# A change to a kernel

A Trainium2 kernel in raw Bass. Each change is traced through the code before it is run; then its result is given, and at the end why.

## The inputs

From the reference program:

~~~python
kernel_name = 'mk_decoder_postln_d2_seqx_r8_4d0361'
~~~

The reference program's inputs, by name, type and shape:

~~~text
x: float32 [4, 256, 128]
ctx_1024: float32 [4, 256, 128]
L0_attn_Wq: float32 [128, 1024]
L0_attn_bq: float32 [1024]
L0_attn_Wk: float32 [128, 1024]
L0_attn_bk: float32 [1024]
L0_attn_Wv: float32 [128, 1024]
L0_attn_bv: float32 [1024]
L0_attn_Wo: float32 [1024, 128]
L0_attn_bo: float32 [128]
L0_xattn_Wq: float32 [128, 1024]
L0_xattn_Wkv: float32 [128, 2048]
L0_xattn_Wo: float32 [1024, 128]
L0_xattn_null_kv: float32 [2, 64]
L0_xattn_q_scale: float32 [64]
L0_xattn_k_scale: float32 [64]
L0_xattn_ln_in_g: float32 [128]
L0_xattn_ln_in_b: float32 [128]
L0_xattn_ln_ctx_g: float32 [128]
L0_xattn_ln_ctx_b: float32 [128]
L0_xattn_ln_out_g: float32 [128]
L0_xattn_ln_out_b: float32 [128]
L0_ffn_ln1_g: float32 [128]
L0_ffn_ln1_b: float32 [128]
L0_ffn_ln2_g: float32 [128]
L0_ffn_ln2_b: float32 [128]
L0_ffn_Wq: float32 [128, 128]
L0_ffn_bq: float32 [128]
L0_ffn_Wk: float32 [128, 128]
L0_ffn_bk: float32 [128]
L0_ffn_Wv: float32 [128, 128]
L0_ffn_bv: float32 [128]
L0_ffn_Wp: float32 [128, 128]
L0_ffn_bp: float32 [128]
L0_ffn_gate_W: float32 [128, 8]
L0_ffn_gate_b: float32 [8]
L0_ffn_exp_W1: float32 [8, 128, 512]
L0_ffn_exp_b1: float32 [8, 512]
L0_ffn_exp_W2: float32 [8, 512, 128]
L0_ffn_exp_b2: float32 [8, 128]
L1_attn_Wq: float32 [128, 128]
L1_attn_bq: float32 [128]
L1_attn_Wk: float32 [128, 128]
L1_attn_bk: float32 [128]
L1_attn_Wv: float32 [128, 128]
L1_attn_bv: float32 [128]
L1_ffn_w1_w: float32 [512, 128]
L1_ffn_w1_s: float32 [512]
L1_ffn_w2_w: float32 [512, 128]
L1_ffn_w2_s: float32 [512]
L1_ffn_h1_w: float32 [512, 512]
L1_ffn_h1_s: float32 [512]
L1_ffn_h2_w: float32 [512, 512]
L1_ffn_h2_s: float32 [512]
L1_ffn_w3_w: float32 [128, 512]
L1_ffn_w3_s: float32 [128]
~~~

## The kernel

This version passes the check below. Parts that the changes do not touch are left out, as marked.

~~~python
from contextlib import ExitStack
import concourse.bass as bass
from concourse import mybir
F32 = mybir.dt.float32
BF16 = mybir.dt.bfloat16
I32 = mybir.dt.int32
U32 = mybir.dt.uint32
ALU = mybir.AluOpType
ACT = mybir.ActivationFunctionType
AX = mybir.AxisListType
B, S, D = 4, 256, 128
P = 128
NC = B * S // P
CB = S // P
H, A = 16, 64
# ... lines 16 to 22 stand in the diff
NORM_EPS = 1e-12
MASKED = 1e30
# ... lines 25 to 38 left out
        self.eng, self.sem, self.n = eng, sem, 0
# ... lines 40 to 47 left out
    def step(self, ins):
        self.done(ins)
        self.eng.wait_ge(self.sem, self.n)
def decoder(nc, t):
    ctx = ExitStack()
    with ctx:
        def sb(name, shape, dt=F32):
            return ctx.enter_context(nc.sbuf_tensor(name, shape, dt))
        def sem(name):
            return ctx.enter_context(nc.semaphore(name))
        RING = 4
        ring = ctx.enter_context(nc.psum_tensor("ring", [P, RING, 512], F32))
        ptb = ctx.enter_context(nc.psum_tensor("ptb", [P, CB, 512], F32))
        obank = ctx.enter_context(nc.psum_tensor("obank", [P, 512], F32))
        misc = ctx.enter_context(nc.psum_tensor("misc", [P, 512], F32))
        x_res = sb("x_res", [P, NC, D])
        ctx_tok = sb("ctx_tok", [P, NC, D])
        cols = sb("cols", [P, NCOLS])
        rows = sb("rows", [P, NROWS])
        ident = sb("ident", [P, P])
# ... lines 68 to 74 stand in the diff
        def col(name, i=0, lo=0, hi=P):
            o = COLS[name][0] + i
            return cols[lo:hi, o:o + 1]
# ... lines 78 to 82 left out
        st = sb("st", [P, NC, 6])
# ... lines 84 to 95 stand in the diff
            lo, n = taken[0], 1
            for d in shape[1:]:
                n *= d
            taken[0] += n
            assert taken[0] <= ARENA
            names = "abcd"[:len(shape) - 1]
            return arena[0:shape[0], lo:lo + n].rearrange(f"p ({' '.join(names)}) -> p {' '.join(names)}",
                                                          **dict(zip(names, shape[1:])))
# ... lines 104 to 130 left out
        loadN = sem("loadN")
# ... lines 132 to 188 left out
        misc_done, misc_free = sem("misc_done"), sem("misc_free")
# ... lines 190 to 211 left out
        G = 4
        NG = H // G
        NGR = B * NG
        CT = 1
# ... lines 216 to 221 left out
        loadE = [sem(f"loadE{e}") for e in range(E)]
        taken[0] = 0
# ... lines 224 to 230 left out
        nmax, nrs = take([P, NGR, 8]), take([P, NGR, 8])
# ... lines 232 to 251 stand in the diff
            s0 = NG * b
            late = int(b < B - 1)
# ... lines 254 to 258 left out
        for b in range(B):
# ... lines 260 to 267 stand in the diff
              "c_var", "c_rstd", "c_xhat", "c_dve_steps", "c_pool_steps"])
        ring_at, misc_at = {}, {}
# ... lines 270 to 276 left out
        for s in range(STEPS):
# ... lines 278 to 286 left out
            if s - C_AT >= FIRST:
# ... lines 288 to 318 stand in the diff
                n = {"proj": HT, "gate1": HB, "fin": 2, "ln_f": 2, "le_f": 2}.get(name, 1)
# ... lines 320 to 322 left out
        fill, n = {}, 0
# ... lines 324 to 327 left out
        def ln_chunks(f):
            kind, hf, i = f
            return range(HT * hf + 2 * i, HT * hf + 2 * i + 2) if kind[2:] == "_f" else range(HT * hf, HT * hf + HT)
# ... lines 331 to 346 stand in the diff
                t_ring_at[kind, u, i] = len(t_ring_at)
        def xbank(f):
            return (obank, misc)[x_at[f] % 2]
        taken[0] = 0
# ... lines 351 to 353 left out
        sc = take([P, NT, CB * H])
        smax, ssum = take([P, B, CB * H]), take([P, B, CB * H])
# ... lines 356 to 366 stand in the diff
                sp.dma_start(xTa[:, 0:S], t["xT"][0]).then_inc(load_first, 16)
                sp.dma_start(A_wq[:, 0:2 * P], t["A_wq"][:, 0:2 * P]).then_inc(load_first, 16)
                sp.dma_start(A_wv[:, :], t["A_wv"]).then_inc(loadW["A_wv"], 16)
# ... lines 370 to 373 left out
                sp.dma_start(ctx_tok[:, :, :], t["ctx"].rearrange("(j p) d -> p j d", p=P)).then_inc(loadA, 16)
                sp.dma_start(rows[:, :], t["rows"].partition_broadcast(P)).then_inc(loadA, 16)
                sp.dma_start(B_wo[:, :, :], t["B_wo"].rearrange("(a p) d -> p a d", p=P)).then_inc(loadW["B_wo"], 16)
# ... lines 377 to 392 stand in the diff
                        sp.wait_ge(t_hat, hat_at["ln_f", hf, i] + 2)
                        sp.dma_start(t["out"].rearrange("(j p) d -> p j d", p=P)[:, j:j + 2, :], x_res[:, j:j + 2, :]).then_inc(stored, 16)
                sp.wait_ge(stored, 64)
            @block.scalar
            def _(act):
# ... lines 398 to 402 left out
                def narrow_step(s):
# ... lines 404 to 437 left out
                    if CT < s <= NGR + CT:
                        g = s - CT - 1
                        act.wait_ge(c_o_done, g + 1)
                        if g >= 2:
                            act.wait_ge(misc_done, misc_at["tr", g - 2] + 1)
                        nc.scalar.copy(oT4[g % 2][:, :], obank[:, 0:S]).then_inc(c_o_free, 1)
                def tail_step(step):
# ... lines 445 to 451 stand in the diff
                            t0, t1 = [HB * k * (HB * k + 1) // 2 for k in (hf, hf + 1)]
                            nc.scalar.activation(sc[:, t0:t1, :], sc[:, t0:t1, :], ACT.Exp, scale=float(HD) ** -0.5).then_inc(d_exp, 1)
                        elif kind == "gate1":
                            act.wait_ge(x_done, x_at[f] + 1)
                            if hf:
                                act.wait_ge(x_done, x_at["gate2", 0, 0] + 1)
                            nc.scalar.activation(gl[i][:, :, :].rearrange("p c s -> p (c s)"), xbank(f)[:, :], ACT.Gelu_apprx_tanh)\
# ... lines 459 to 471 stand in the diff
                        nc.scalar.activation(f_a[:, u, i, :], ring[:, n % RING, :], ACT.Silu, scale=col("F_s1", i)).then_inc(silu_ready, 1)
                    elif kind in ("hid1", "hid2"):
                        n = t_ring_at[kind, u, i]
                        dst, s = (f_b, "F_h1") if kind == "hid1" else (f_a, "F_h2")
# ... lines 476 to 564 left out
            def _(pe):
# ... lines 566 to 574 left out
                def t_bank(key):
                    n = t_ring_at[key]
# ... lines 577 to 583 stand in the diff
                    if u == 0:
                        pe.wait_ge(c_ring_free, G * (g + 1))
# ... lines 586 to 599 left out
                def narrow_extra(e, s):
                    kind, b = e
                    if misc_at[e]:
# ... lines 603 to 609 stand in the diff
                    for c in range(CB):
# ... lines 611 to 626 left out
                        elif kind == "GATE":
# ... lines 628 to 633 stand in the diff
                        b, q = s // NG, s % NG
# ... lines 635 to 676 left out
                    if 0 <= s < NGR - 1:
                        mask(s + 1, 0)
# ... lines 679 to 684 stand in the diff
                        if f not in x_at:
                            continue
                        if x_at[f] >= 2:
                            pe.wait_ge(x_free, x_at[f] - 1)
                        else:
# ... lines 690 to 705 stand in the diff
                                ins = nc.tensor.transpose(bank[:, j * P:(j + 1) * P], x_res[:, HT * hf + j, :], ident[:, :])
# ... lines 707 to 718 left out
                        elif kind == "gate2":
                            pe.wait_ge(h_ready, HB * (hf + 1))
                            for k in range(HB):
                                for c in range(CB):
                                    for fc in range(CB):
                                        ins = nc.tensor.matmul(bank[:, (CB * k + c) * P:(CB * k + c + 1) * P], gl[k][:, fc, c * P:(c + 1) * P],
                                                               ctx_tok[:, CB * (HB * hf + k) + fc, :], start=fc == 0, stop=fc == CB - 1)
# ... lines 726 to 747 stand in the diff
                        if i == 0:
                            pe.wait_ge(x_free, x_at["T_e", hf, 0] + 1)
                        for w, weights in enumerate((F_w1, F_w2)):
                            nc.tensor.matmul(t_bank(("gated", hf, i, w)), weights[:, i * P:(i + 1) * P], xn_all[:, hf * 512:(hf + 1) * 512],
                                             start=True, stop=True).then_inc(t_ring_done, 1)
                    elif kind in ("hid1", "hid2"):
                        hf = u
                        w, src = (F_h1, f_a) if kind == "hid1" else (F_h2, f_b)
                        bank = t_bank((kind, hf, i))
# ... lines 757 to 762 left out
                    elif kind == "last":
                        hf = u
# ... lines 765 to 771 stand in the diff
                                if tc == 0:
                                    pe.wait_ge(t_ring_free, t_ring_at["hid2", hf, kc] + 1)
# ... lines 774 to 920 left out
            def _(dve):
# ... lines 922 to 929 left out
                def ln_begin(src):
# ... lines 931 to 936 left out
                    ins.then_inc(var_ready, 1)
# ... lines 938 to 964 stand in the diff
                    t_ch.step(ins)
# ... lines 966 to 1006 left out
                def narrow_step(s):
# ... lines 1008 to 1038 left out
                    for e in c_then[s]:
# ... lines 1040 to 1054 left out
                        elif kind == "X2":
                            nc.vector.tensor_scalar(xn_all[:, b * S:(b + 1) * S], misc[:, 0:S], col("C_ln2_g"), col("C_ln2_b"), ALU.mult,
                                                    ALU.add).then_inc(misc_free, 1)
# ... lines 1058 to 1063 stand in the diff
                        xh = x_res[:, HT * hf:HT * hf + HT, :]
                        if f in x_at:
                            if kind == "gate1":
                                dve.wait_ge(gl_ready, HB * hf + i + 1)
                            else:
# ... lines 1069 to 1079 stand in the diff
                                ins = nc.vector.tensor_tensor(qkv[:, j // CB, j % CB, :], bank[:, 0:3 * D], row("D_b"), ALU.add)
                            elif kind == "gate1":
                                g = gl[i][:, :, :].rearrange("p c s -> p (c s)")
                                ins = nc.vector.tensor_tensor(g, g, bank[:, :], ALU.mult)
                            ins.then_inc(x_free, 1)
# ... lines 1085 to 1094 stand in the diff
                            half_end(f)
                        elif kind == "fin":
                            js = slice(HT * hf + 2 * i, HT * hf + 2 * i + 2)
# ... lines 1098 to 1104 left out
                        elif kind == "mix":
# ... lines 1106 to 1119 stand in the diff
                        dve.wait_ge(t_ring_done, n + 1)
# ... lines 1121 to 1298 left out
            def _(pool):
# ... lines 1300 to 1317 left out
                ch.step(nc.gpsimd.affine_select(out=hmask[:, :], in_=hmask[:, :], compare_op=ALU.is_ge, fill=0.0,
                                                base=0, pattern=[[-HD, H]], channel_multiplier=1))
                ch.step(nc.gpsimd.affine_select(out=hmask[:, :], in_=hmask[:, :], compare_op=ALU.is_ge, fill=0.0,
                                                base=HD - 1, pattern=[[HD, H]], channel_multiplier=-1))
# ... lines 1322 to 1325 left out
                for k in (0, 2):
                    nc.gpsimd.affine_select(out=causal[:, k * P:(k + 1) * P], in_=causal[:, k * P:(k + 1) * P], compare_op=ALU.is_ge, fill=MASKED,
                                            base=0, pattern=[[-1, P]], channel_multiplier=1)
# ... lines 1329 to 1340 stand in the diff
                        b = (s + 1) // NG
                        pool.wait_ge(misc_free, misc_at["QK", b] + 1)
# ... lines 1343 to 1347 left out
                    for kind, b in c_then[s]:
                        if kind == "OUT":
# ... lines 1350 to 1357 stand in the diff
                            t_ch.step(nc.gpsimd.tensor_tensor(veps[:, j:j + n], mv[:, j:j + n, 1], const[:, 1, 0:n], ALU.add))
                            nc.gpsimd.tensor_tensor(rstd[:, j:j + n], veps[:, j:j + n], half[:, 0:n], ALU.pow).then_inc(t_rstd, 1)
# ... lines 1360 to 1408 left out
def layout(i):
# ... lines 1410 to 1419 left out
    for k in ("q", "k", "v"):
# ... lines 1421 to 1429 stand in the diff
        w = i[f"L1_ffn_{k}_w"].T
# ... lines 1431 to 1463 left out
~~~

## The check

Each version is built for the chip and then run in the instruction-level simulator with its race detector on. The run must end, and the outputs must be finite and agree with the reference within bounds. A version can fail by a data race, a semaphore race, a deadlock, NaN or inf, wrong values, a read of memory that it has not written, or a refusal by the build. The simulator fills memory that was never written with NaN and refuses most reads of bytes that still belong to an earlier tile.

## Change 1, to the kernel above

~~~diff
--- before.py
+++ after.py
@@ -16,7 +16,9 @@
 PAIRS = H // 2
 HD = D // H
 E, FF = 8, 4 * D
-FILL = [1, 1, 1, 1, 2, 3, 2]
+FILL = [0, 0, 0, 2, 2, 2, 2, 2]
+MORE, TILES, REGION = 7, 15, 512
+PACK = 2 * FF + FF // 128 + D
 ARENA = 40000
 FC = FF // P
 LN_EPS = 1e-5
@@ -68,7 +70,9 @@
         CONSTS = [-0.5, LN_EPS, float(A) ** 0.5, -float(A) ** 0.5]
         const = sb("const", [P, len(CONSTS), 64])
         C_wq, C_wk, C_wv, C_wp = [sb("C_w" + n, [P, D]) for n in "qkvp"]
-        M_gw, M_b2 = sb("M_gw", [P, E]), sb("M_b2", [E, D])
+        M_gw = sb("M_gw", [P, E])
+        tri, ones = sb("tri", [P, P], BF16), sb("ones", [P, P], BF16)
+        picked, zero = sb("picked", [P, NC, E], BF16), sb("zero", [P, D])
         hmask, gmask = sb("hmask", [P, H]), sb("gmask", [P, H // 4])
         causal, identb = sb("causal", [P, P + S], BF16), sb("identb", [P, P], BF16)
         half = const[:, 0, :]
@@ -84,12 +88,15 @@
         mv = sb("mv", [P, NC, 2])
         veps = sb("veps", [P, NC])
         rstd = sb("rstd", [P, NC])
+        xs_dram = [nc.dram_tensor("xs%d" % i, (E * REGION, D), F32, kind="Internal").ap() for i in range(2)]
+        ys_dram = [nc.dram_tensor("ys%d" % i, (E * REGION, D), F32, kind="Internal").ap() for i in range(2)]
         xn_all = sb("xn_all", [P, NC * P])
         hat = sb("hat", [P, NC, D])
         ys = [sb("y%d" % i, [P, CB, D]) for i in range(2)]
         y2, xhat = sb("y2", [P, CB, D]), sb("xhat", [P, CB, D])
         scrap = sb("scrap", [P, 1])
-        topi, iot, iof = sb("topi", [P, NC, E], U32), sb("iot", [P, E], I32), sb("iof", [P, E])
+        topi, iot, iof = sb("topi", [P, NC, E], U32), sb("iot", [P, 2 * E + 3 + 2 * MORE], I32), sb("iof", [P, 2 * E + 3 + 2 * MORE])
+        posi, listed = sb("posi", [P, NC, 2], I32), sb("listed", [P, 2, 2, MORE], I32)
         arena = sb("arena", [P, ARENA])
         taken = [0]
         def take(shape):
@@ -232,20 +239,26 @@
         x1 = take([P, 2, CB, D])
         lmv2, lve2, lrs2 = take([P, B, CB, 2]), take([P, B, CB]), take([P, B, CB])
         ARENA_TOP = taken[0]
-        M_w1, M_w2, M_b1 = take([P, E, FF]), take([P, E, FC, D]), take([P, E, FC])
+        M_st, M_dy = take([P, E, PACK]), [take([P, PACK]) for i in range(2)]
         ctxT, D_w = take([P, B, S]), take([P, 3 * D])
         F_w1, F_w2 = take([P, FF]), take([P, FF])
         F_h1, F_h2, F_w3 = take([P, FC, FF]), take([P, FC, FF]), take([P, FC, D])
-        mid = [take([P, FC, 512]) for i in range(2)]
+        mid = [take([P, FC, P]) for i in range(3)]
+        xst, xdy, xT = take([P, E, D]), [take([P, D]) for i in range(2)], take([P, 3, P])
+        ysb = take([P, 4, D])
+        chosen, placed = take([P, NC, 2, E]), take([P, CB, 2, E])
+        here, posf, counts, over, big = take([P, CB, E]), take([P, CB, 2]), take([P, E]), take([P, E]), take([P, E, 3])
+        scan = [take([P, 4 + E]) for i in range(4)]
+        under, weighed = take([P, MORE, E]), take([P, MORE, E])
+        n_under, n_over, first, base = take([P, MORE]), take([P, MORE]), take([P, MORE]), take([P, MORE])
         logits, top = take([P, NC, E]), take([P, NC, E])
         topf = take([P, NC, 2])
         gap, e2, w01 = take([P, NC]), take([P, NC]), take([P, NC, 2])
-        wa, wb, wts = take([P, NC, E]), take([P, NC, E]), take([P, NC, E])
-        wT = take([E, NC * P])
+        wa = take([P, NC, E])
         FIRST = -3
         C_AT = NP + 2
         OVER = C_AT + FIRST
-        CSTEPS = NGR + CT + 6
+        CSTEPS = NGR + CT + 7
         c_extras = {s: [] for s in range(FIRST, CSTEPS)}
         c_dve = {s: [] for s in range(FIRST, CSTEPS)}
         for b in range(B):
@@ -260,8 +273,9 @@
             late = int(b < B - 1)
             c_extras[NG * b + NG + CT + 4 + late].append(("X2", b))
             c_extras[NG * b + NG + CT + 5 + late].append(("GATE", b))
+            c_extras[NG * b + NG + CT + 6 + late].append(("RANK", b))
         c_first = {s: [e for e in c_extras[s] if e[0] in ("QK", "V", "OT")] for s in c_extras}
-        c_then = {s: [e for e in c_extras[s] if e[0] in ("OUT", "X2", "GATE")] for s in c_extras}
+        c_then = {s: [e for e in c_extras[s] if e[0] in ("OUT", "X2", "GATE", "RANK")] for s in c_extras}
         (c_ring_done, c_ring_free, c_max, c_pt_done, c_pt_free, c_pt_act, c_o_done, c_o_free, c_ones, kz_pool,
          c_var, c_rstd, c_xhat, c_dve_steps, c_pool_steps) = map(sem, [
              "c_ring_done", "c_ring_free", "c_max", "c_pt_done", "c_pt_free", "c_pt_act", "c_o_done", "c_o_free", "c_ones", "kz_pool",
@@ -288,31 +302,36 @@
                 count_narrow(s - C_AT)
         for s in range(STEPS - C_AT, CSTEPS):
             count_narrow(s)
-        U = 2 * E
+        U = 2 * TILES
         HT = NC // 2
         HB = B // 2
         steps = []
         for u in range(U):
             steps.append(("mid", u, 0))
-            if u:
-                steps.append(("out", u - 1, 0))
-        steps.append(("out", U - 1, 0))
+            if u >= 2:
+                steps.append(("out", u - 2, 0))
+        steps += [("out", U - 2, 0), ("out", U - 1, 0)]
+        def tile_of(u):
+            hf, i = u // TILES, u % TILES
+            return (hf, i, None) if i < E else (hf, i, MORE * hf + i - E)
+        def expert_w(u):
+            hf, i, n = tile_of(u)
+            w = M_st[:, i, :] if n is None else M_dy[n % 2][:, :]
+            return w[:, 0:FF], w[:, FF:2 * FF].rearrange("p (h d) -> p h d", d=D), w[:, 2 * FF:2 * FF + FC], w[:, 2 * FF + FC:PACK]
+        def unit(n):
+            return TILES * (n // MORE) + E + n % MORE
         for hf in range(2):
             steps += [("gated", hf, i) for i in range(FC)]
             steps += [("hid1", hf, i) for i in range(FC)] + [("hid2", hf, i) for i in range(FC)]
             steps.append(("last", hf, 0))
         before = {e: [] for e in steps + [("end", 0, 0)]}
-        before["out", 0, 0] += [("gate", 0, 0)]
-        before["mid", 6, 0] += [("wT", 0, 0)]
-        before["out", 5, 0] += [("b2", 0, 0), ("gate", 1, 0)]
-        before["mid", 7, 0] += [("wT", 1, 0)]
-        before["out", 6, 0] += [("b2", 1, 0)]
         for hf, at in enumerate([
-                {"ln_c": ("mid", 9, 0), "le_c": ("mid", 9, 0), "T_c": ("mid", 10, 0), "proj": ("out", 9, 0), "score": ("out", 9, 0),
-                 "mix": ("out", 10, 0), "ln_d": ("mid", 12, 0), "le_d": ("mid", 12, 0), "T_d": ("out", 12, 0), "gate1": ("mid", 14, 0),
-                 "gate2": ("out", 13, 0), "ln_e": ("mid", 15, 0), "le_e": ("mid", 15, 0), "T_e": ("out", 15, 0),
-                 "fin": ("gated", 1, 0), "ln_f": ("gated", 1, 2), "le_f": ("gated", 1, 3)},
-                {"ln_c": ("gated", 0, 0), "le_c": ("gated", 0, 2), "T_c": ("gated", 0, 3), "proj": ("hid1", 0, 0), "score": ("hid1", 0, 0),
+                {"gate": ("mid", 4, 0), "gath": ("mid", 17, 0), "comb": ("mid", 22, 0), "ln_c": ("mid", 22, 0), "le_c": ("mid", 23, 0),
+                 "T_c": ("mid", 24, 0), "proj": ("mid", 25, 0), "score": ("mid", 26, 0), "mix": ("mid", 27, 0), "ln_d": ("mid", 28, 0),
+                 "le_d": ("out", 27, 0), "T_d": ("out", 28, 0), "gate1": ("gated", 0, 0), "gate2": ("gated", 0, 0), "ln_e": ("gated", 0, 0),
+                 "le_e": ("gated", 0, 0), "T_e": ("gated", 0, 0), "fin": ("gated", 1, 0), "ln_f": ("gated", 1, 2), "le_f": ("gated", 1, 3)},
+                {"gate": ("mid", 19, 0), "gath": ("gated", 0, 0), "comb": ("gated", 0, 1), "ln_c": ("gated", 0, 1), "le_c": ("gated", 0, 2),
+                 "T_c": ("gated", 0, 3), "proj": ("hid1", 0, 0), "score": ("hid1", 0, 0),
                  "mix": ("hid1", 0, 1), "ln_d": ("hid1", 0, 1), "le_d": ("hid1", 0, 1), "T_d": ("hid2", 0, 1), "gate1": ("hid2", 0, 2),
                  "gate2": ("hid2", 0, 3), "ln_e": ("hid2", 0, 3), "le_e": ("hid2", 0, 3), "T_e": ("last", 0, 0)}]):
             for name, e in at.items():
@@ -331,16 +350,13 @@
         x_at, t_ring_at, ln_at, hat_at = {}, {}, {}, {}
         for e in ORDER:
             for f in before[e]:
-                if f[0] in ("wT", "b2", "T_c", "proj", "T_d", "gate1", "gate2", "T_e"):
+                if f[0] in ("T_c", "proj", "T_d", "gate1", "gate2", "T_e"):
                     x_at[f] = len(x_at)
                 if f[0].startswith("ln_"):
                     ln_at[f] = len(ln_at)
                     hat_at[f] = sum(len(ln_chunks(g)) for g in hat_at)
             kind, u, i = e
-            if kind == "mid":
-                for hc in range(FC):
-                    t_ring_at["mid", u, hc] = len(t_ring_at)
-            elif kind == "gated":
+            if kind == "gated":
                 for w in range(2):
                     t_ring_at["gated", u, i, w] = len(t_ring_at)
             elif kind in ("hid1", "hid2"):
@@ -356,11 +372,17 @@
         att = take([P, B, CB * D])
         gl = [take([P, CB, S]) for i in range(HB)]
         f_a, f_b = take([P, 2, FC, 512]), take([P, 2, FC, 512])
+        gath = take([P, HT, 2, D])
         assert taken[0] <= ARENA_TOP
-        (t_ring_done, t_ring_free, out_done, out_free, x_done, x_free, t_var, t_rstd, t_hat, gap_ready, e2_ready, wts_ready, iot_ready,
+        sel_ready, pos_ready, list_ready = sem("sel_ready"), sem("pos_ready"), sem("list_ready")
+        zero_set, zeroed, tile_done, tile_free = sem("zero_set"), sem("zeroed"), sem("tile_done"), sem("tile_free")
+        mid_done, mid_free, y_ready, combined = sem("mid_done"), sem("mid_free"), sem("y_ready"), sem("combined")
+        scattered, gathered, xs_in = [[sem(n + str(i)) for i in range(2)] for n in ("scattered", "gathered", "xs_in")]
+        loadD, y_out = [sem("loadD%d" % i) for i in range(2)], [sem("y_out%d" % i) for i in range(4)]
+        (t_ring_done, t_ring_free, out_done, out_free, x_done, x_free, t_var, t_rstd, t_hat, gap_ready, e2_ready, iot_ready,
          last_done, fin_read, d_arg, d_exp, gl_ready, h_ready, silu_ready, t_dve, t_pool, stored) = map(sem, [
              "t_ring_done", "t_ring_free", "out_done", "out_free", "x_done", "x_free", "t_var", "t_rstd", "t_hat", "gap_ready", "e2_ready",
-             "wts_ready", "iot_ready", "last_done", "fin_read", "d_arg", "d_exp", "gl_ready", "h_ready", "silu_ready", "t_dve", "t_pool", "stored"])
+             "iot_ready", "last_done", "fin_read", "d_arg", "d_exp", "gl_ready", "h_ready", "silu_ready", "t_dve", "t_pool", "stored"])
         with nc.Block() as block:
             @block.sync
             def _(sp):
@@ -377,16 +399,49 @@
                 sp.dma_start(B_wq[:, :], t["B_wq"]).then_inc(loadW["B_wq"], 16)
                 sp.dma_start(A_wo[:, :, :], t["A_wo"].rearrange("(a p) d -> p a d", p=P)).then_inc(loadW["A_wo"], 16)
                 sp.dma_start(B_wkv[:, :], t["B_wkv"]).then_inc(loadW["B_wkv"], 16)
-                for dst, src in [(C_wq, "C_wq"), (C_wk, "C_wk"), (C_wv, "C_wv"), (C_wp, "C_wp"), (M_gw, "M_gw"), (M_b2, "M_b2")]:
+                for dst, src in [(C_wq, "C_wq"), (C_wk, "C_wk"), (C_wv, "C_wv"), (C_wp, "C_wp"), (M_gw, "M_gw")]:
                     sp.dma_start(dst[:, :], t[src]).then_inc(loadN, 16)
+                sp.wait_ge(zero_set, 1)
+                for hf in range(2):
+                    sp.dma_start(xs_dram[hf].rearrange("(n p) d -> p n d", p=P), zero[:, :].unsqueeze(1).broadcast_to([P, E * REGION // P, D]))\
+                        .then_inc(zeroed, 16)
                 sp.wait_ge(misc_free, misc_at["CX", B - 1, 0] + 1)
                 for e in range(E):
-                    for dst, src in [(M_w1[:, e, :], t["M_w1"][e]), (M_b1[:, e, :], t["M_b1"][e]), (M_w2[:, e, :, :], t["M_w2"][e])]:
-                        sp.dma_start(dst, src).then_inc(loadE[e], 16)
+                    sp.dma_start(M_st[:, e, :], t["M_pack"][e]).then_inc(loadE[e], 16)
                 for dst, src in [(D_w[:, :], t["D_w"]), (ctxT[:, :, :], t["ctxT"].rearrange("b p s -> p b s")),
                                  (F_w1[:, :], t["F_w1"]), (F_w2[:, :], t["F_w2"]), (F_h1[:, :, :], t["F_h1"]),
                                  (F_h2[:, :, :], t["F_h2"]), (F_w3[:, :, :], t["F_w3"])]:
                     sp.dma_start(dst, src).then_inc(loadF, 16)
+                def tokens(hf):
+                    sp.wait_ge(scattered[hf], 16 * 2 * HT)
+                    sp.dma_start(xst[:, :, :], xs_dram[hf].rearrange("(e r) d -> r e d", r=REGION)[0:P]).then_inc(xs_in[hf], 16)
+                def expert(n):
+                    hf, i, k = n // MORE, n % MORE, n % 2
+                    if i == 0:
+                        sp.wait_ge(list_ready, hf + 1)
+                    if n >= 2:
+                        sp.wait_ge(y_ready, unit(n - 2) + 1)
+                    e = sp.value_load(listed[0:1, hf, 0, i:i + 1], min_val=0, max_val=E - 1)
+                    row_ = sp.value_load(listed[0:1, hf, 1, i:i + 1], min_val=0, max_val=E * REGION - P)
+                    sp.dma_start(xdy[k][:, :], xs_dram[hf][bass.ds(row_, P), :]).then_inc(loadD[k], 16)
+                    sp.dma_start(M_dy[k][:, :], t["M_pack"][bass.ds(e, 1)].rearrange("o p f -> (o p) f")).then_inc(loadD[k], 16)
+                    return row_
+                def result(u, row_):
+                    hf, i, n = tile_of(u)
+                    sp.wait_ge(y_ready, u + 1)
+                    to = ys_dram[hf][REGION * i:REGION * i + P, :] if n is None else ys_dram[hf][bass.ds(row_, P), :]
+                    sp.dma_start(to, ysb[:, u % 4, :]).then_inc(y_out[u % 4], 16)
+                where = {}
+                tokens(0)
+                for n in range(2):
+                    where[unit(n)] = expert(n)
+                for u in range(U):
+                    result(u, where.get(u))
+                    for n in range(2, 2 * MORE):
+                        if unit(n - 2) == u:
+                            where[unit(n)] = expert(n)
+                    if u == E:
+                        tokens(1)
                 for hf in range(2):
                     for i in range(2):
                         j = HT * hf + 2 * i
@@ -445,7 +500,7 @@
                     for f in before[step]:
                         kind, hf, i = f
                         if kind == "gate":
-                            act.wait_ge(gap_ready, hf + 1)
+                            act.wait_ge(gap_ready, HB * (hf + 1))
                             nc.scalar.activation(e2[:, HT * hf:HT * hf + HT], gap[:, HT * hf:HT * hf + HT], ACT.Exp).then_inc(e2_ready, 1)
                         elif kind == "mix":
                             act.wait_ge(d_arg, hf + 1)
@@ -459,13 +514,19 @@
                                 .then_inc(gl_ready, 1)
                     kind, u, i = step
                     if kind == "mid":
-                        if u >= 2:
-                            act.wait_ge(out_done, u - 1)
+                        for v in ([0, 1] if u == 0 else [u + 1] if u + 1 < U else []):
+                            act.wait_ge(tile_done, v + 1)
+                            if v >= 3:
+                                act.wait_ge(mid_done, v - 2)
+                            nc.scalar.activation(xT[:, v % 3, :], ring[:, 3, 0:P], ACT.Identity, bias=col("C_ln2_b"), scale=col("C_ln2_g"))\
+                                .then_inc(tile_free, 1)
+                        act.wait_ge(mid_done, u + 1)
+                        if u >= 3:
+                            act.wait_ge(out_done, u - 2)
+                        b1 = expert_w(u)[2]
                         for hc in range(FC):
-                            n = t_ring_at["mid", u, hc]
-                            act.wait_ge(t_ring_done, n + 1)
-                            nc.scalar.activation(mid[u % 2][:, hc, :], ring[:, n % RING, :], ACT.Gelu, bias=M_b1[:, u % E, hc:hc + 1])\
-                                .then_inc(t_ring_free, 1)
+                            ins = nc.scalar.activation(mid[u % 3][:, hc, :], ring[:, u % 3, hc * P:(hc + 1) * P], ACT.Gelu, bias=b1[:, hc:hc + 1])
+                        ins.then_inc(mid_free, 1)
                     elif kind == "gated":
                         n = t_ring_at["gated", u, i, 0]
                         act.wait_ge(t_ring_done, n + 1)
@@ -577,7 +638,8 @@
                     if n >= RING:
                         pe.wait_ge(t_ring_free, n - RING + 1)
                     else:
-                        pe.wait_ge(c_ring_free, G * NGR)
+                        pe.wait_ge(mid_free, U)
+                        pe.wait_ge(tile_free, U)
                     return ring[:, n % RING, :]
                 def narrow_tiles(g, u):
                     n = TU * g + u
@@ -603,7 +665,7 @@
                         pe.wait_ge(misc_free, misc_at[e])
                     xb = xn_all[:, b * S:(b + 1) * S]
                     if s == FIRST:
-                        pe.wait_ge(loadN, 96)
+                        pe.wait_ge(loadN, 80)
                     if kind == "QK":
                         nc.tensor.matmul(misc[:, 0:S], C_wq[:, :], xb, start=True, stop=True)
                         ins = nc.tensor.matmul(misc[:, S:2 * S], C_wk[:, :], xb, start=True, stop=True)
@@ -628,6 +690,21 @@
                             if c == 0:
                                 pe.wait_ge(misc_free, misc_at["X2", b] + 1)
                             ins = nc.tensor.matmul(misc[:, c * E:(c + 1) * E], xc, M_gw[:, :], start=True, stop=True)
+                        elif kind == "RANK":
+                            if c == 0:
+                                pe.wait_ge(sel_ready, b + 1)
+                                nc.tensor.matmul(misc[:, 0:CB * E], tri[:, :], picked[:, CB * b:CB * b + CB, :], start=True, stop=False,
+                                                 skip_group_check=True)
+                                ins = nc.tensor.matmul(misc[:, E:2 * E], ones[:, :], picked[:, CB * b, :], start=False, stop=True,
+                                                       skip_group_check=True)
+                            elif b % 2:
+                                for j in (CB * b - 2, CB * b - 1):
+                                    nc.tensor.matmul(misc[:, 0:CB * E].rearrange("p (c e) -> p c e", c=CB), ones[:, :],
+                                                     picked[:, j, :].unsqueeze(1).broadcast_to([P, CB, E]), start=False, stop=True,
+                                                     skip_group_check=True)
+                                for j in range(4):
+                                    ins = nc.tensor.matmul(misc[:, CB * E:(CB + 1) * E], ones[:, :], picked[:, CB * b - 2 + j, :], start=j == 0,
+                                                           stop=j == 3, skip_group_check=True)
                     ins.then_inc(misc_done, 1)
                 def narrow_step(s):
                     if 0 <= s < NGR:
@@ -679,6 +756,18 @@
                         mask(s + 1, 1)
                     if CT <= s < NGR + CT:
                         narrow_tiles(s - CT, 2)
+                def turn(u):
+                    hf, i, n = tile_of(u)
+                    if u == 0:
+                        pe.wait_ge(c_ring_free, G * NGR)
+                    else:
+                        pe.wait_ge(tile_free, u)
+                    if n is None:
+                        pe.wait_ge(xs_in[hf], 16)
+                    else:
+                        pe.wait_ge(loadD[n % 2], 32 * (n // 2 + 1))
+                    x = xst[:, i, :] if n is None else xdy[n % 2][:, :]
+                    nc.tensor.transpose(ring[:, 3, 0:P], x, ident[:, :]).then_inc(tile_done, 1)
                 def tail_step(step):
                     for f in before[step]:
                         kind, hf, i = f
@@ -690,16 +779,7 @@
                             pe.wait_ge(c_o_free, NGR)
                             pe.wait_ge(misc_free, len(misc_at))
                         bank = xbank(f)
-                        if kind == "wT":
-                            pe.wait_ge(wts_ready, hf + 1)
-                            for j in range(HT):
-                                ins = nc.tensor.transpose(bank[0:E, j * P:(j + 1) * P], wts[:, HT * hf + j, :], ident[:, :])
-                        elif kind == "b2":
-                            pe.wait_ge(x_free, x_at["wT", hf, 0] + 1)
-                            for j in range(HT):
-                                ins = nc.tensor.matmul(bank[:, j * P:(j + 1) * P], wT[:, (HT * hf + j) * P:(HT * hf + j + 1) * P], M_b2[:, :],
-                                                       start=True, stop=True)
-                        elif kind in ("T_c", "T_d", "T_e"):
+                        if kind in ("T_c", "T_d", "T_e"):
                             n = hat_at["ln" + kind[1:], hf, 0]
                             for j in range(HT):
                                 pe.wait_ge(t_hat, n + j + 1)
@@ -726,22 +806,29 @@
                         ins.then_inc(x_done, 1)
                     kind, u, i = step
                     if kind == "mid":
-                        e, hf = u % E, u // E
-                        pe.wait_ge(loadE[e], 48)
+                        for v in ([0, 1] if u == 0 else [u + 1] if u + 1 < U else []):
+                            turn(v)
+                        hf, i, n = tile_of(u)
+                        w1 = expert_w(u)[0]
+                        pe.wait_ge(tile_free, u + 1)
+                        if n is None:
+                            pe.wait_ge(loadE[i], 16)
+                        if u >= 3:
+                            pe.wait_ge(mid_free, u - 2)
                         for hc in range(FC):
-                            nc.tensor.matmul(t_bank(("mid", u, hc)), M_w1[:, e, hc * P:(hc + 1) * P], xn_all[:, hf * 512:(hf + 1) * 512],
-                                             start=True, stop=True).then_inc(t_ring_done, 1)
+                            ins = nc.tensor.matmul(ring[:, u % 3, hc * P:(hc + 1) * P], w1[:, hc * P:(hc + 1) * P], xT[:, u % 3, :],
+                                                   start=True, stop=True)
+                        ins.then_inc(mid_done, 1)
                     elif kind == "out":
-                        pe.wait_ge(t_ring_free, t_ring_at["mid", u, FC - 1] + 1)
+                        w2 = expert_w(u)[1]
+                        pe.wait_ge(mid_free, u + 1)
                         if u >= 2:
-                            pe.wait_ge(out_free, u - 1)
+                            pe.wait_ge(y_ready, u - 1)
                         else:
                             pe.wait_ge(c_pt_free, 2 * NGR)
                             pe.wait_ge(c_pt_act, NGR)
-                        for tc in range(HT):
-                            for hc in range(FC):
-                                ins = nc.tensor.matmul(ptb[:, u % 2, tc * P:(tc + 1) * P], mid[u % 2][:, hc, tc * P:(tc + 1) * P],
-                                                       M_w2[:, u % E, hc, :], start=hc == 0, stop=hc == FC - 1)
+                        for hc in range(FC):
+                            ins = nc.tensor.matmul(ptb[:, u % 2, 0:D], mid[u % 3][:, hc, :], w2[:, hc, :], start=hc == 0, stop=hc == FC - 1)
                         ins.then_inc(out_done, 1)
                     elif kind == "gated":
                         hf = u
@@ -765,7 +852,7 @@
                         for tc in range(HT):
                             piece = tc // 2
                             if tc % 2 == 0 and hf == 0:
-                                pe.wait_ge(out_free, U - 1 + piece)
+                                pe.wait_ge(y_ready, U - 1 + piece)
                             elif tc % 2 == 0:
                                 pe.wait_ge(fin_read, piece + 1)
                             for kc in range(FC):
@@ -938,27 +1025,64 @@
                     lns[0] += 1
                 c_ch = Chain(dve, c_dve_steps)
                 t_ch = Chain(dve, t_dve)
-                def gate(hf):
-                    js = slice(HT * hf, HT * hf + HT)
-                    for j in range(HT * hf, HT * hf + HT):
+                def pick(b):
+                    js = slice(CB * b, CB * b + CB)
+                    for j in range(CB * b, CB * b + CB):
                         ins = nc.vector.max(top[:, j, :], logits[:, j, :])
                     t_ch.step(ins)
                     nc.vector.tensor_tensor(gap[:, js], top[:, js, 1], top[:, js, 0], ALU.subtract).then_inc(gap_ready, 1)
-                    for j in range(HT * hf, HT * hf + HT):
+                    for j in range(CB * b, CB * b + CB):
                         ins = nc.vector.max_index(topi[:, j, :], top[:, j, :], logits[:, j, :])
                     t_ch.step(ins)
                     t_ch.step(nc.vector.tensor_copy(topf[:, js, :], topi[:, js, 0:2]))
+                    dve.wait_ge(iot_ready, 2)
+                    t_ch.step(nc.vector.tensor_tensor(chosen[:, js, :, :], iof[:, 0:E].unsqueeze(1).unsqueeze(1).broadcast_to([P, CB, 2, E]),
+                                                      topf[:, js, :].unsqueeze(3).broadcast_to([P, CB, 2, E]), ALU.is_equal))
+                    nc.vector.tensor_tensor(picked[:, js, :], chosen[:, js, 0, :], chosen[:, js, 1, :], ALU.add).then_inc(sel_ready, 1)
+                def place(b, free):
+                    js = slice(CB * b, CB * b + CB)
+                    ins = nc.vector.tensor_tensor(here[:, :, :], misc[:, 0:CB * E].rearrange("p (c e) -> p c e", c=CB),
+                                                  iof[:, E:2 * E].unsqueeze(1).broadcast_to([P, CB, E]), ALU.add)
+                    if b % 2:
+                        ins = nc.vector.tensor_copy(counts[:, :], misc[:, CB * E:(CB + 1) * E])
+                    ins.then_inc(misc_free, 1)
+                    dve.wait_ge(misc_free, free)
+                    t_ch.step(nc.vector.tensor_tensor(placed[:, :, :, :], here[:, :, :].unsqueeze(2).broadcast_to([P, CB, 2, E]),
+                                                      chosen[:, js, :, :], ALU.mult))
+                    t_ch.step(nc.vector.tensor_reduce(posf[:, :, :], placed[:, :, :, :], AX.X, ALU.add))
+                    nc.vector.tensor_copy(posi[:, js, :], posf[:, :, :]).then_inc(pos_ready, 1)
+                def tile_list(hf):
+                    o = 2 * E
+                    t_ch.step(nc.vector.tensor_tensor(big[:, :, :], counts[:, :].unsqueeze(2).broadcast_to([P, E, 3]),
+                                                      iof[:, o:o + 3].unsqueeze(1).broadcast_to([P, E, 3]), ALU.is_gt))
+                    nc.vector.tensor_reduce(over[:, :], big[:, :, :], AX.X, ALU.add)
+                    t_ch.step(nc.vector.tensor_reduce(scan[0][:, 4:], big[:, :, :], AX.X, ALU.add))
+                    for k in range(3):
+                        t_ch.step(nc.vector.tensor_tensor(scan[k + 1][:, 4:], scan[k][:, 4:], scan[k][:, 4 - 2 ** k:4 + E - 2 ** k], ALU.add))
+                    number, row0 = iof[:, o + 3:o + 3 + MORE], iof[:, o + 3 + MORE:o + 3 + 2 * MORE]
+                    t_ch.step(nc.vector.tensor_tensor(under[:, :, :], scan[3][:, 4:].unsqueeze(1).broadcast_to([P, MORE, E]),
+                                                      number.unsqueeze(2).broadcast_to([P, MORE, E]), ALU.is_le))
+                    t_ch.step(nc.vector.tensor_tensor(weighed[:, :, :], under[:, :, :], over[:, :].unsqueeze(1).broadcast_to([P, MORE, E]), ALU.mult))
+                    nc.vector.tensor_reduce(n_under[:, :], under[:, :, :], AX.X, ALU.add)
+                    t_ch.step(nc.vector.tensor_reduce(n_over[:, :], weighed[:, :, :], AX.X, ALU.add))
+                    t_ch.step(nc.vector.scalar_tensor_tensor(first[:, :], n_under[:, :], float(REGION), row0, ALU.mult, ALU.add))
+                    t_ch.step(nc.vector.scalar_tensor_tensor(base[:, :], n_over[:, :], -float(P), first[:, :], ALU.mult, ALU.add))
+                    nc.vector.tensor_scalar(listed[:, hf, 0, :], n_under[:, :], float(E - 1), None, ALU.min)
+                    nc.vector.tensor_scalar(listed[:, hf, 1, :], base[:, :], float(E * REGION - P), None, ALU.min).then_inc(list_ready, 1)
+                def gate(hf):
+                    js = slice(HT * hf, HT * hf + HT)
                     dve.wait_ge(e2_ready, hf + 1)
                     t_ch.step(nc.vector.tensor_scalar(wa[:, js, 0], e2[:, js], 1.0, None, ALU.add))
                     t_ch.step(nc.vector.reciprocal(w01[:, js, 0], wa[:, js, 0]))
                     t_ch.step(nc.vector.tensor_tensor(w01[:, js, 1], w01[:, js, 0], e2[:, js], ALU.mult))
-                    dve.wait_ge(iot_ready, 2)
-                    for k, dst in enumerate([wa, wb]):
-                        t_ch.step(nc.vector.tensor_tensor(dst[:, js, :], iof[:, :].unsqueeze(1).broadcast_to([P, HT, E]),
-                                                        topf[:, js, k:k + 1].broadcast_to([P, HT, E]), ALU.is_equal))
-                        t_ch.step(nc.vector.tensor_tensor(dst[:, js, :], dst[:, js, :], w01[:, js, k:k + 1].broadcast_to([P, HT, E]), ALU.mult))
-                    nc.vector.tensor_tensor(wts[:, js, :], wa[:, js, :], wb[:, js, :], ALU.add).then_inc(wts_ready, 1)
-                    dve.wait_ge(wts_ready, hf + 1)
+                def combine(hf):
+                    dve.wait_ge(gathered[hf], 16 * 2 * HT)
+                    for k in range(2):
+                        for j in range(HT):
+                            x = x_res[:, HT * hf + j, :]
+                            ins = nc.vector.scalar_tensor_tensor(x, gath[:, j, k, :], w01[:, HT * hf + j, k:k + 1], x, ALU.mult, ALU.add)
+                        t_ch.step(ins)
+                    dve.sem_inc(combined, 1)
                 def half_begin(f):
                     for j in ln_chunks(f):
                         ins = nc.vector.bn_stats(st[:, j, :], x_res[:, j, :])
@@ -1058,6 +1182,12 @@
                         elif kind == "GATE":
                             nc.vector.tensor_tensor(logits[:, CB * b:CB * b + CB, :], misc[:, 0:CB * E].rearrange("p (c e) -> p c e", c=CB),
                                                     rowb("M_gb", CB), ALU.add).then_inc(misc_free, 1)
+                            dve.wait_ge(misc_free, misc_at[e] + 1)
+                            pick(b)
+                        elif kind == "RANK":
+                            place(b, misc_at[e] + 1)
+                            if b % 2:
+                                tile_list(b // 2)
                 def tail_step(step):
                     for f in before[step]:
                         kind, hf, i = f
@@ -1069,11 +1199,9 @@
                                 dve.wait_ge(x_done, x_at[f] + 1)
                             bank = xbank(f)
                             tok = bank[:, :].rearrange("p (j d) -> p j d", d=D)
-                            if kind == "wT":
-                                ins = nc.vector.tensor_copy(wT[:, hf * 512:(hf + 1) * 512], bank[0:E, :])
-                            elif kind in ("T_c", "T_d", "T_e"):
+                            if kind in ("T_c", "T_d", "T_e"):
                                 ins = nc.vector.tensor_copy(xn_all[:, hf * 512:(hf + 1) * 512], bank[:, :])
-                            elif kind in ("b2", "gate2"):
+                            elif kind == "gate2":
                                 ins = nc.vector.tensor_tensor(xh, tok, xh, ALU.add)
                             elif kind == "proj":
                                 j = HT * hf + i
@@ -1085,10 +1213,12 @@
                             if kind == "gate1":
                                 dve.wait_ge(x_free, x_at[f] + 1)
                                 dve.sem_inc(h_ready, 1)
-                            if kind in ("gate2", "b2", "proj"):
+                            if kind in ("gate2", "proj"):
                                 dve.wait_ge(x_free, x_at[f] + 1)
                         elif kind == "gate":
                             gate(hf)
+                        elif kind == "comb":
+                            combine(hf)
                         elif f in ln_at:
                             half_begin(f)
                         elif kind.startswith("le_"):
@@ -1106,14 +1236,10 @@
                             mix(hf)
                     kind, u, i = step
                     if kind == "out":
-                        hf = u // E
                         dve.wait_ge(out_done, u + 1)
-                        for tc in range(HT):
-                            j = HT * hf + tc
-                            ins = nc.vector.scalar_tensor_tensor(x_res[:, j, :], ptb[:, u % 2, tc * P:(tc + 1) * P],
-                                                                 wts[:, j, u % E:u % E + 1], x_res[:, j, :], ALU.mult, ALU.add)
-                        ins.then_inc(out_free, 1)
-                        dve.wait_ge(out_free, u + 1)
+                        if u >= 4:
+                            dve.wait_ge(y_out[u % 4], 16 * (u // 4))
+                        nc.vector.tensor_tensor(ysb[:, u % 4, :], ptb[:, u % 2, 0:D], expert_w(u)[3], ALU.add).then_inc(y_ready, 1)
                     elif kind == "gated":
                         n = t_ring_at["gated", u, i, 1]
                         dve.wait_ge(silu_ready, FC * u + i + 1)
@@ -1329,12 +1455,22 @@
                 nc.gpsimd.tensor_copy(identb[:, :], ident[:, :])
                 lns = 0
                 c_ch = Chain(pool, c_pool_steps)
-                nc.gpsimd.iota(iot[:, :], [[1, E]], 0, 0).then_inc(iot_ready, 1)
+                nc.gpsimd.memset(zero[:, :], 0.0).then_inc(zero_set, 1)
+                ch.step(nc.gpsimd.memset(ones[:, :], 1.0))
+                nc.gpsimd.affine_select(out=tri[:, :], in_=ones[:, :], compare_op=ALU.is_ge, fill=0.0, base=-1, pattern=[[1, P]], channel_multiplier=-1)
+                o = 2 * E
+                nc.gpsimd.iota(iot[:, 0:E], [[1, E]], 0, 0)
+                nc.gpsimd.iota(iot[:, E:o], [[REGION, E]], 0, 0)
+                nc.gpsimd.iota(iot[:, o:o + 3], [[P, 3]], P, 0)
+                nc.gpsimd.iota(iot[:, o + 3:o + 3 + MORE], [[1, MORE]], 0, 0)
+                nc.gpsimd.iota(iot[:, o + 3 + MORE:], [[P, MORE]], P, 0).then_inc(iot_ready, 1)
                 pool.wait_ge(iot_ready, 1)
                 nc.gpsimd.tensor_copy(iof[:, :], iot[:, :]).then_inc(iot_ready, 1)
                 t_ch = Chain(pool, t_pool)
                 def narrow_step(s):
                     if s == FIRST:
+                        for k in range(4):
+                            nc.gpsimd.memset(scan[k][:, 0:4], 0.0)
                         c_ch.step(nc.gpsimd.memset(vtn[:, :, :, :, HD:], 0.0))
                         nc.gpsimd.memset(vtn[:, :, :, :, HD], 1.0).then_inc(c_ones, 1)
                     if -1 <= s < NGR - 1 and (s + 1) % NG == 0:
@@ -1350,8 +1486,27 @@
                             pool.wait_ge(c_var, b + 1)
                             c_ch.step(nc.gpsimd.tensor_tensor(lve2[:, b, :], lmv2[:, b, :, 1], const[:, 1, 0:CB], ALU.add))
                             nc.gpsimd.tensor_tensor(lrs2[:, b, :], lve2[:, b, :], half[:, 0:CB], ALU.pow).then_inc(c_rstd, 1)
+                    for kind, b in c_then[s]:
+                        if kind == "RANK":
+                            pool.wait_ge(pos_ready, b + 1)
+                            if b == 0:
+                                pool.wait_ge(zeroed, 32)
+                            for j in range(CB * b, CB * b + CB):
+                                for k in range(2):
+                                    nc.gpsimd.indirect_dma_start(xs_dram[b // HB], bass.IndirectOffsetOnAxis(posi[:, j, k:k + 1], 0), hat[:, j, :], None)\
+                                        .then_inc(scattered[b // HB], 16)
                 def tail_step(step):
                     for f in before[step]:
+                        if f[0] == "gath":
+                            hf = f[1]
+                            for k in range(4):
+                                pool.wait_ge(y_out[k], 16 * len(range(k, TILES * (hf + 1), 4)))
+                            if hf:
+                                pool.wait_ge(combined, 1)
+                            for j in range(HT):
+                                for k in range(2):
+                                    nc.gpsimd.indirect_dma_start(gath[:, j, k, :], None, ys_dram[hf],
+                                                                 bass.IndirectOffsetOnAxis(posi[:, HT * hf + j, k:k + 1], 0)).then_inc(gathered[hf], 16)
                         if f in ln_at:
                             j, n = ln_chunks(f)[0], len(ln_chunks(f))
                             pool.wait_ge(t_var, ln_at[f] + 1)
@@ -1421,9 +1576,10 @@
         a["C_w" + k] = i["L0_ffn_W" + k]
     a["C_wp"] = i["L0_ffn_Wp"]
     a["M_gw"] = i["L0_ffn_gate_W"]
-    a["M_w1"], a["M_b2"] = i["L0_ffn_exp_W1"], i["L0_ffn_exp_b2"]
-    a["M_b1"] = i["L0_ffn_exp_b1"].reshape(E, FC, P).transpose(0, 2, 1)
-    a["M_w2"] = i["L0_ffn_exp_W2"].reshape(E, FC, P, D).transpose(0, 2, 1, 3)
+    w2 = i["L0_ffn_exp_W2"].reshape(E, FC, P, D).transpose(0, 2, 1, 3).reshape(E, P, FF)
+    b1 = i["L0_ffn_exp_b1"].reshape(E, FC, P).transpose(0, 2, 1)
+    b2 = np.broadcast_to(i["L0_ffn_exp_b2"][:, None, :], (E, P, D))
+    a["M_pack"] = np.concatenate([i["L0_ffn_exp_W1"], w2, b1, b2], axis=2)
     a["D_w"] = np.concatenate([i[f"L1_attn_W{k}"].T for k in "qkv"], axis=1)
     a["F_w1"], a["F_w2"] = i["L1_ffn_w1_w"].T, i["L1_ffn_w2_w"].T
     for k in ("h1", "h2", "w3"):
~~~

### Trace

1. Hunks in order.
- Constants: FILL (7 to 8 entries), MORE=7, TILES=15, REGION=512, PACK=1024+4+128=1156.
- SBUF: M_b2 goes; tri, ones, picked (bf16), zero, posi, listed come; iot and iof widen to 33.
- DRAM: xs and ys, two each of 4096x128.
- Arena: M_st, M_dy, xst, xdy, xT, ysb, mid x3, routing scratch; wb, wts, wT go.
- Schedule: RANK extras, CSTEPS+1, U=30, new `before` tables.
- SP: zero fill, tokens, expert, result.
- ACT: xT and Gelu on ring banks 3 and u%3.
- PE: RANK on misc, turn, mid, out on ptb.
- DVE: pick, place, tile_list, combine, ysb.
- Pool: constants, scan memset, scatter, gath.
- Host layout: M_pack.

2. RANK schedule. The last batch has late=0: 12+4+1+6=23, and CSTEPS=16+1+7=24, so key 23 exists. b=2 lands on 4*2+4+1+6+1=20. Whether `count_narrow` counts every kind is in left-out lines.

3. Are ranks right? `affine_select ... base=-1, pattern=[[1, P]], channel_multiplier=-1` keeps m-p-1>=0, a strict triangle. For b=0 the first matmul covers columns 0:16 with start=True; the ones matmul adds chunk 0 into columns 8:16. For b=1 chunks 0 and 1 are added to both chunks through a broadcast rhs. The counts group at 16:24 uses start on j==0; that clears the bank's bits, but columns 0:16 receive no further matmul. The Trainium skill's PSUM page says bits are cleared, not data, so the ranks stay. Counts are sums of 0/1 products in fp32, exact.

4. Who orders picked and misc? DVE `picked ... then_inc(sel_ready, 1)`, PE `pe.wait_ge(sel_ready, b + 1)`. `place` reads misc, increments misc_free on its last read, and waits for misc_at[e]+1 before using here. In odd b the copy of counts carries the increment and is issued after the here instruction on the strict FIFO Vector queue. Closed for these.

5. Tile list. Thresholds from iota are 128, 256, 384. Slot i: n_under = experts with inclusive prefix <= i; row = 512*e + 128*(i+1) - 128*n_over. With expert 0 over by one and expert 3 by one: slot 0 gives e=0, row 128; slot 1 gives e=3, n_over=1, row 1536+256-128=1664, which is 3*512+128. Correct. Can seven slots be too few? 1024 picks per half; eight experts over 128 would need 1032, and 385+385+129 gives 3+3+1=7. Eight extras cannot arise.

6. Prefix shifts: slices 4-1, 4-2, 4-4 need scan[k][:, 0:4] zero; Pool writes those at FIRST. The last DVE read is far later, after Pool-produced c_rstd waits. But FIRST falls at combined step OVER = NP-1, while the first phase may still use the arena; its extents and guards are in left-out lines. This stays open.

7. Scatter. For half 0: batches 0,1, two chunks, two k: 8 DMAs, 128 increments; `sp.wait_ge(scattered[hf], 16 * 2 * HT)` = 128. `pool.wait_ge(zeroed, 32)` covers both zero fills. Each DMA has one k and ranks distinct per expert, so indices are unique inside one DMA and disjoint between DMAs. The writer of hat in the narrow phase is not printed; its overwriting by fin comes after comb, hence after gathered and y_out.

8. SP order. tokens(0), expert(0), expert(1), result(0)... expert(2) follows result(8), since unit(0)=8; y_ready 9 is already held. tokens(1) follows result(8): xst readers are tiles 0 to 7, finished by y_ready 9. expert(7) follows result(13) and waits list_ready 2, raised in the narrow phase. expert(9) follows result(23), unit(7)=23. loadD: n=0 waits 32, n=2 waits 64; n=2's DMAs are issued only after y_ready 9, after turn(8) consumed 32. No early crossing.

9. Tail pipeline. u=0: PE turn(0) after c_ring_free 64; ACT copies, tile_free 1; PE turn(1); then mid 0 waits tile_free 1 and ACT then waits mid_done 1. u=3: PE turn(4) waits tile_free 4, mid 3 waits mid_free 1 for bank 0; ACT waits mid_done 2 for xT slot 4%3=1, and out_done 1 before mid slot 0; PE issued out 0 after mid 2. u=29: no new turn; out 27, 28, 29 follow. No cycle. ptb slot u%2 waits y_ready u-1. Bank 3 alternates between transpose and ACT.

10. ysb slot: DVE u=4 waits y_out[0] 16. y_out increments of one slot are serial, because DMA u needs y_ready u+1, which needed DMA u-4. gath half 0 waits 64,64,64,48 for k=0..3 (tiles 0 to 14: 4,4,4,3). Full sums, so all data has landed.

11. Do unused slots collide? With T extras, slots i>=T give n_under=8, row >= 4224, clamped by `float(E * REGION - P)` to 3968, expert 7. With T=5, units 13 and 14 both write ys_dram[0] rows 3968:4096, on y_out[1] and y_out[2]. SP waits y_ready between them, which proves y_out of u-4, not u-1. The DMA page says two DMAs on one queue are not ordered in completion. The contents are identical: same rows of xs, same expert weights. So values cannot be wrong, but a detector that tracks register-addressed DRAM writes on one queue would object.

12. Is step 11 harmful for expert 7 holding over 384 rows? The clamped tile then recomputes precisely those rows with the same weights, same result. Values hold.

13. Gather and combine. ys rows gathered are positions below each count, written by static tile or listed extra, so no NaN rows. `combined` guards gath reuse. w01 for half 0 comes from gate before mid 4; half 1 before mid 19; comb at mid 22 and gated 1. Residual adds k=0 then k=1 with t_ch.step between.

14. Ends. t_bank for n<4 waits mid_free 30 and tile_free 30; t_ring_at restarts at gated, matching the fewer increments. last waits y_ready 29 and 30 for ptb. loadN: five loads, 80. loadE: one load, 16. M_pack widths 512+512+4+128=1156 match the slices. The removed wts_ready, and out_free, which nothing raises any more, have no printed waiters.

15. Space. New upper arena is about 22.9k elements against about 20.7k before; ARENA_TOP is unprinted, so the 40000 sum cannot be formed. The 28 value_load registers on SP depend on an allocator not shown.

16. Weighing. Arithmetic, semaphore counts and slot reuse all close. The open places are the repeated clamped ys write (step 11), the early scan memset (step 6), and space. The riskiest new access is the register-addressed ys write; its gather is closed by `pool.wait_ge(y_out[k], 16 * len(range(k, TILES * (hf + 1), 4)))`. A pass is forecast, with a data race on the clamped rows as the main alternative.

Verdict before the run: it passes the check (chance of passing: 60 in 100).

### Result

The version deadlocked.

~~~text
DeadlockException: Deadlock detected!
simulate(): machine quiescent with 7 timeline(s) still parked — deadlock:
  Core 0: SP waits for DVE, DVE waits for PE, PE waits for SP.
  Core 0: SP is stuck at I-163 (DMACopy, kernel.py:433): y_ready (Sem179) is 7 and must be >= 8. DVE I-8212 (TensorTensor, kernel.py:1242) would add 1, but comes 1 instruction after I-8211, where DVE is stuck; 22 more instructions would add to it.
  Core 0: DVE is stuck at I-8211 (EventSemaphore, just before kernel.py:1242): out_done (Sem195) is 7 and must be >= 8. PE I-5611 (Matmult, kernel.py:831) would add 1, but comes 10 instructions after I-5599, where PE is stuck; 22 more instructions would add to it.
  Core 0: PE is stuck at I-5599 (Matmult, kernel.py:770): loadD0 (Sem187) is 32 and must be >= 64. SP I-189 (DMACopy, kernel.py:426) would add 16, but comes 9 instructions after I-163, where SP is stuck; 11 more instructions would add to it.
  Core 0: ACT is stuck at I-1924 (EventSemaphore, just before kernel.py:521): tile_done (Sem175) is 10 and must be >= 11. PE I-5599 (Matmult, kernel.py:770) would add 1, but PE is stuck at it; 19 more instructions would add to it.
  Core 0: PL is stuck at I-8953 (EventSemaphore, just before kernel.py:1508): y_out0 (Sem189) is 32 and must be >= 64. SP I-165 (DMACopy, kernel.py:433) would add 16, but comes 1 instruction after I-163, where SP is stuck; 5 more instructions would add to it.
~~~

## Trying a fix

PE is stuck in `turn(10)`: loadD0 is 32, not 64. SP brings tile 10 with `expert(2)`, which reuses slot 0 after `result(8)` and so needs y_ready 9. But `("mid", 9, 0)` issues `turn(u + 1)` before outs 7 and 8, because `("out", u - 2, 0)` follows `mid u`. SP waits at `result(7)` for y_ready 8, DVE for out_done 8, PE for SP. ACT (tile_done 11) and PL (y_out0 64) are victims. Two slots under that lookahead and lag set it off; tiles 11 to 14 and 25 to 29 repeat it. For those tiles a repair can put out u-2 before the transpose, on PE and ACT alike. Three slots would still deadlock at `turn(11)`; four need arena room that the printed lines do not prove.

~~~diff
--- before.py
+++ after.py
@@ -307,8 +307,11 @@
         HB = B // 2
         steps = []
+        def reloaded(u):
+            return u % TILES >= E + 2
+        def turns(u):
+            return [v for v in (u, u + 1) if v < U and (v == u) == (v == 0 or reloaded(v))]
         for u in range(U):
-            steps.append(("mid", u, 0))
-            if u >= 2:
-                steps.append(("out", u - 2, 0))
+            pair = [("mid", u, 0)] + ([("out", u - 2, 0)] if u >= 2 else [])
+            steps += pair[::-1] if reloaded(u) else pair
         steps += [("out", U - 2, 0), ("out", U - 1, 0)]
         def tile_of(u):
@@ -515,5 +518,5 @@
                     kind, u, i = step
                     if kind == "mid":
-                        for v in ([0, 1] if u == 0 else [u + 1] if u + 1 < U else []):
+                        for v in turns(u):
                             act.wait_ge(tile_done, v + 1)
                             if v >= 3:
@@ -807,5 +810,5 @@
                     kind, u, i = step
                     if kind == "mid":
-                        for v in ([0, 1] if u == 0 else [u + 1] if u + 1 < U else []):
+                        for v in turns(u):
                             turn(v)
                         hf, i, n = tile_of(u)
~~~

For each reloaded tile, out u-2 now precedes `turn(u)`, so y_ready u-1 lets SP issue the load that PE awaits. `turns` names every tile once, in order, on both engines, and `mid 14` issues turns 14 and 15. No memory or count changes. The `before` events keep their relative order. The main risk is a race that the deadlock hid: clamped result writes to the same `ys_dram` rows, as step 11 feared, or the early scan memset. Chance of passing: 60 in 100.

The patched version produced NaN or inf.

~~~text
NonfiniteError: ys0 has 16128 nan elements, 98.4375% of the runs that the gather moves
~~~

### A second try, on top of the first

The first deadlock is gone: the run reaches a gather of half 0, and another fault now shows. `ys0` has 16128 NaN elements, 126 of the 128 rows of 128 that one gather moves. Each static tile writes its expert's ranks 0 to 127, so those rows are likely ranks from 128 up that no listed tile wrote. `row_` comes from the prefix sums, whose slices `4 - 2 ** k` read the pad `scan[k][:, 0:4]`. Pool zeroes it once at FIRST, combined step NP-1, in the arena that SP reuses for `M_st` only after the last CX. A first-phase write after that memset likely spoils the pad, and so the prefixes and rows built on it. Step 6 left this open. A repair must zero the pads where they are read, in DVE order.

~~~diff
--- before.py
+++ after.py
@@ -1057,4 +1057,6 @@
                 def tile_list(hf):
                     o = 2 * E
+                    for k in range(3):
+                        nc.vector.memset(scan[k][:, 0:4], 0.0)
                     t_ch.step(nc.vector.tensor_tensor(big[:, :, :], counts[:, :].unsqueeze(2).broadcast_to([P, E, 3]),
                                                       iof[:, o:o + 3].unsqueeze(1).broadcast_to([P, E, 3]), ALU.is_gt))
@@ -1473,6 +1475,4 @@
                 def narrow_step(s):
                     if s == FIRST:
-                        for k in range(4):
-                            nc.gpsimd.memset(scan[k][:, 0:4], 0.0)
                         c_ch.step(nc.gpsimd.memset(vtn[:, :, :, :, HD:], 0.0))
                         nc.gpsimd.memset(vtn[:, :, :, :, HD], 1.0).then_inc(c_ones, 1)
~~~

The zeros are now written by DVE just before the prefix sums, long after the first phase, and the `t_ch` wait on `big` stands between them and their readers. No count or space changes. The weak point is the inference: no printed line shows who writes the pad, so the unwritten rows may have another origin, such as the row registers of SP. The clamped writes of step 11 remain a second risk. Chance of passing: 42 in 100.

The patched version passed the check.

The NaN run shows the cycle gone for tiles 10 to 14, since the gather of half 0 waits for the results of tiles 0 to 14. The pass shows it gone for tiles 25 to 29 too, and shows that zeroing the pads on DVE removes the NaN, so the two patches together cure both faults, though they were not run on a chip. That a first-phase write spoiled the pad was guessed at left-out lines, and the runs name no writer. Reloaded tiles give up the transpose one step ahead. The second try's "must zero the pads where they are read" is too strict: with `scan` in an `sb` tensor outside the arena, the early memset could stay, if there is room.

## Why change 1 failed

The deciding rule of the deadlock is that each queue starts a blocked instruction's successors only after it. The Trainium skill's page on TensorE lets PE pull only LDWEIGHTS ahead, while matmuls stay in order. Before the change no cycle could form here: each expert's weights were loaded once, and no load on SP waited for a result of the tail's mid and out steps. A chip would hang too, since the semaphore waits are the same.

The second fault has its own rule. A value set once in a shared arena holds only if no other write reaches those bytes before its last read. The printed memset follows `if s == FIRST:` with no wait; a guard or a later writer could only stand in left-out lines. Before the change there were no pads, and the expert weights entered the arena behind `sp.wait_ge(misc_free, misc_at["CX", B - 1, 0] + 1)`.

The trace in hindsight. Step 8 placed the load correctly ("expert(2) follows result(8)"), and "y_ready 9 is already held" is true at that point, since `result(8)` itself waits for it. But the step never asked whether PE could reach out 8 without that load. Step 9's "No cycle" is false: the only transposes it traced were `turn(0)`, `turn(1)` and `turn(4)`, all static tiles. Step 16's "semaphore counts and slot reuse all close" repeated that error. Step 8 also noted "expert(9) follows result(23)" and passed over the same cycle: `turn(25)` in mid 24 precedes out 22 and out 23.

Step 6 was right to leave the early `scan` memset open: moving it was the one change between the NaN and the pass. Step 5's example holds only with zero pads, and step 13's "so no NaN rows" rested on that list, so the NaN run contradicts it.

Step 11's clamped writes can still meet in one `ys_dram` range in the patched version. Step 11's reason that both write the same contents does not depend on their order.

To carry over. When a queue loads a reused buffer only after a later stage's result, and the consumer prefetches ahead of that stage, trace every reuse of the slot. Compare the index of the result that releases the load with the last result the consumer has issued before it waits for that load. For a constant kept in a shared arena, ask also who may still write its bytes between its setting and its reading.
